# A change to a kernel

A Trainium2 kernel in raw Bass for eight cores. Each change is traced through the code before it is run; then its result is given, and at the end why.

## The inputs

From the reference program:

~~~python
kernel_name = 'mk_adaln_d1_jaxref_1024_c1c37a'
~~~

The reference program's inputs, by name, type and shape, before any split over the cores:

~~~text
L0_attn_x: float32 [16, 2048, 1024]
L0_attn_W_el: float32 [1024, 24]
L0_attn_b_el: float32 [24]
L0_attn_W_le: float32 [24, 1024]
L0_attn_b_le: float32 [1024]
L0_ffn_W1: float32 [4096, 1024]
L0_ffn_W2: float32 [1024, 4096]
L0_ffn_ln_g: float32 [1024]
L0_ffn_ln_b: float32 [1024]
L0_ffn_router_W: float32 [512, 1024]
L0_ffn_router_b: float32 [512]
L0_ffn_raw_U: float32 [512, 1024]
L0_ffn_raw_V: float32 [512, 1024]
L0_ffn_gamma: float32 [1, 1, 1024]
L0_c: float32 [16, 1024]
L0_wmod: float32 [1024, 6144]
~~~

## The kernel

This version passes the check below. Parts that the changes do not touch are left out, as marked.

~~~python
import numpy as np
import concourse.bass as bass
import concourse.mybir as mybir
from concourse.ap import AP
from concourse.bass_utils import run_bass_kernel_spmd
F32 = mybir.dt.float32
BF16 = mybir.dt.bfloat16
I32 = mybir.dt.int32
AF = mybir.ActivationFunctionType
ALU = mybir.AluOpType
AXX = mybir.AxisListType.X
E = 1024
T = 256
# ... lines 14 to 19 left out
TPB = SEQ // T
NT = BPC * TPB
# ... lines 22 to 49 left out
def build_nc():
# ... lines 51 to 88 left out
    A = nc.alloc_sbuf_tensor
# ... lines 90 to 94 left out
    xs = A("xs", [128, 6, E], F32)
# ... lines 96 to 98 left out
    xnb = A("xnb", [128, 2, E], BF16)
    h1t = A("h1t", [128, 8, 8, 32], BF16)
    uv = A("uv", [128, 8, T], BF16)
    h2k = A("h2k", [128, 2, E], BF16)
    h2t = A("h2t", [128, 2, 8, T], BF16)
    hid = A("hid", [128, 2, 8, T], BF16)
    tmp = A("tmp", [128, E], F32)
    bsb = A("bsb", [128, 256], F32)
    bcg = A("bcg", [128, 4, E], F32)
# ... lines 108 to 122 left out
    i4 = A("i4", [4, 132], F32)
# ... lines 124 to 132 left out
    st6 = A("st6", [128, 2, 2, 6], F32)
# ... lines 134 to 149 left out
    modr = [rowf[p // 2][0:4, E * (p % 2):E * (p % 2 + 1)] for p in range(5)] + [bcg[0:4, 1, :]]
    gambc = h1t.ap().bitcast(F32).rearrange("p a c j -> p (a c j)")
    rbr = hls[0:1, 0, :]
    x00r = tmp[0:1, :]
    h00r = bcg[0:1, 0, :]
    cmpr = bcg.ap().bitcast(BF16)[0:1, 1, 0:1364]
    tabs = bcg[0:32, 2, 0:512]
    dft = bcg[0:32, 3, :]
# ... lines 158 to 161 left out
    cabst = h2k[:, 0, 0:768]
    nnst = h2k[:, 1, 0:896]
    tmpb = tmp.ap().bitcast(BF16)
# ... lines 165 to 167 left out
    psap = ps.ap()
# ... lines 169 to 179 left out
    def tok(t, g):
        b, t0 = t // TPB, (t % TPB) * T + 128 * g
        return b, t0
    def slot(t, g):
        return (2 * (1 - t) + g) if t < 2 else (2 * t + g) % 6
    names = (
        "cst_d c_d ht_d wle_d wel_d x00_d silu wm_d0 wm_d1 wm_d2 wm_d3 wm_d4 wm_d5 wm_used "
        "lnb_d rb_d row_c gate_ga gate_gb rows_d rows_e "
        "sacol_mm sacol_c cst_c cnt_v cnt_ln dvec_c dbc_mm arg_c sin_a frfi_c "
        "a_mm bb_c w_mm ext_c ext_d cabst_d nnst_d nn_mm nn_c cc_mm cc_a cc_v wels_c mw_mm mwt_c mwf_mm mwel_c "
        "wl_c bc_mm bc_c bcga_d bccb_d bcsb_d bcgb_d h2k_mm h2t_c h1_mm h1_c zk_mm zt_c "
        "rw_d ut_d v_d gam_d cnr_mm cnr_c wg_c mean_mm mean_c wgc_c usq_mm gram_mm diag_c un_v un_a ut_c vsq vg_c sub_mm sub_c "
# ... lines 192 to 198 left out
    S = {n: nc.alloc_semaphore(name=n) for n in names}
    def sync_program(sp):
# ... lines 201 to 207 left out
        row_store(sp, 0, 2, "gate_ga", 1, "rows_d")
        row_store(sp, 2, 3, "row_c", 4, "rows_d")
        row_store(sp, 1, 4, "row_c", 5, "rows_d")
# ... lines 211 to 281 left out
        for q in range(4):
            b, t0 = tok(NT - 1, q // 2)
            cols = slice(512 * (q % 2), 512 * (q % 2) + 512)
            sp.wait_ge(S["last_c"], q + 1)
            sp.dma_start(out=oh[b, t0:t0 + 128, cols], in_=xs[:, slot(NT - 1, q // 2), cols]).then_inc(S["last_d"], 16)
# ... lines 287 to 289 left out
    def wmod_load(sp, i):
        if i >= 6:
            sp.wait_ge(S["wm_used"], i - 5)
        sp.dma_start(out=wm_st[i % 6].rearrange("p (j e) -> p j e", j=2),
                     in_=wmodh[i].rearrange("j p e -> p j e")).then_inc(S[f"wm_d{i % 6}"], 16)
    def row_store(sp, kind, piece, ready, count, done):
        sp.wait_ge(S[ready], count)
        sp.dma_start(out=AP(bcs_h, kind * 4 * E, [[E, 4], [1, E]]), in_=modr[piece]).then_inc(S[done], 16)
    def bc_load(eng, b, kind, done):
        slot_of = (0, 3, 2, 1)[kind]
        eng.dma_start(out=bcg[:, slot_of, :],
                      in_=AP(bcs_h, (kind * 4 + 1 + b) * E, [[0, 128], [1, E]])).then_inc(S[done], 16)
# ... lines 302 to 304 left out
    def h1_store(sp, t, g):
# ... lines 306 to 308 left out
        sp.dma_start(out=xt_h[g], in_=xnb[:, g, :]).then_inc(S[f"xst{g}"], 16)
# ... lines 310 to 316 left out
    def h2_store(sp, t, g):
        sp.wait_ge(S["h2_c"], 2 * t + g + 1)
        sp.dma_start(out=ht_h[g], in_=h2k[:, g, :]).then_inc(S[f"hst{g}"], 16)
    def h2_load(sp, t, g):
        sp.wait_ge(S[f"hst{g}"], 16 * (t - 1))
        for b4 in range(4):
            sp.dma_start(out=h2k[32 * b4:32 * (b4 + 1), g, :].rearrange("p (a r) -> p a r", a=4),
# ... lines 324 to 343 left out
        if k < 20:
            sp.wait_ge(S[f"w2s{l % 4}"], 64)
        sp.dma_start(out=w2r[:, k % 4, :, :].rearrange("p a b -> p (a b)"),
                     in_=AP(w2s_h, 256 * E * l, [[2 * E, 128], [1, 2 * E]])).then_inc(S[f"w2_d{k % 4}"], 16)
    def gpsimd_program(pool):
        pool.dma_start(out=welf, in_=welh.rearrange("p c j -> p (c j)")).then_inc(S["wel_d"], 16)
        pool.dma_start(out=wlef, in_=wleh[:]).then_inc(S["wle_d"], 16)
        x_load(pool, 0)
# ... lines 352 to 359 stand in the diff
        w1_load(pool, 0)
        pool.wait_ge(S["sacol_mm"], 1)
        pool.wait_ge(S["dvec_c"], 1)
        pool.dma_start(out=wgc.ap().rearrange("p c j -> p (c j)"), in_=rwh[:]).then_inc(S["rw_d"], 16)
        for q in range(1, 4):
            w1_load(pool, q)
        pool.wait_ge(S["rows_d"], 48)
        pool.wait_ge(S["bc_mm"], 2)
# ... lines 368 to 382 left out
        pool.dma_start(out=vg.ap().rearrange("p k d -> p (k d)"), in_=vh[:]).then_inc(S["v_d"], 16)
        for s in range(10, 16):
            w2_cast_load(pool, s)
        out_store(pool, 1)
        x_load(pool, 3)
        out_store(pool, 0)
        x_load(pool, 4)
        for t in range(3, NT):
# ... lines 391 to 396 stand in the diff
            s = slot(t, g)
            if t >= 3:
                pool.wait_ge(S[f"x_out{s}"], 16 * ((2 * t + g) // 6))
            pool.dma_start(out=xs[:, s, :], in_=xh[b, t0:t0 + 128, :]).then_inc(S[f"x_in{s}"], 16)
    def out_store(pool, t):
        for g in range(2):
            b, t0 = tok(t, g)
            s = slot(t, g)
            pool.wait_ge(S["x3_c"], (2 * (1 - t) if t < 2 else 2 * t) + g + 1)
            pool.dma_start(out=oh[b, t0:t0 + 128, :], in_=xs[:, s, :]).then_inc(S[f"x_out{s}"], 16)
    def w1_load(pool, q):
        if q >= 2:
            pool.wait_ge(S["wm_used"], 17 + q)
# ... lines 410 to 415 left out
    def tensor_program(pe):
        pe_setup(pe)
        pe_pair(pe)
        for t in range(2, NT):
# ... lines 420 to 423 left out
            else:
                if nxt:
                    pe_lat(pe, n)
                pe_w1(pe, t, 0)
                pe_w1(pe, t, 1)
                if nxt:
                    pe_syn(pe, n)
                pe_w1(pe, t, 2)
                pe_w1(pe, t, 3)
                if nxt:
                    pe_ws(pe, n)
                for p in range(4, 8):
                    pe_w1(pe, t, p)
                if nxt:
                    pe_conv(pe, n, 0)
                pe_w2(pe, t, 0)
                if nxt:
                    pe_conv(pe, n, 1)
                for p in range(8, 12):
                    pe_w1(pe, t, p)
                pe_w2(pe, t, 1)
            for p in range(12, 16 if nxt else 14):
                pe_w1(pe, t, p)
            pe_w2(pe, t, 2)
            if not nxt:
                pe_w1(pe, t, 14)
                pe_w1(pe, t, 15)
            if nxt:
                pe_route(pe, n, 0)
                pe_w2(pe, t, 3, (0, 2))
                pe_route(pe, n, 1)
                pe_w2(pe, t, 3, (2, 4))
                pe_dyn(pe, t)
            else:
                pe_last(pe, t)
    def pe_third(pe):
        pe_w1(pe, 2, 0)
# ... lines 461 to 478 stand in the diff
        pe_lat(pe, 1)
        pe_syn(pe, 1)
        pe_prep_router(pe)
        pe_ws(pe, 1)
        pe_h2(pe, 0, 2, 0)
        pe_conv(pe, 1, 0)
        pe_h2(pe, 0, 2, 1)
        pe_pw1(pe, 0, 0)
        pe_conv(pe, 1, 1)
        for p in range(1, 7):
            pe_pw1(pe, 0, p)
        pe_prep_mean(pe)
        pe_pw1(pe, 0, 7)
        pe_h2(pe, 1, 0, 0)
        pe_h2(pe, 1, 0, 1)
        pe_pw1(pe, 1, 0)
        pe_pw1(pe, 1, 1)
        pe_prep_gram(pe)
# ... lines 497 to 507 stand in the diff
        pe_sub(pe, 0, (0, 2))
        pe.wait_ge(S["gate_gb"], 1)
        pe.wait_ge(S["h1_c"], 6)
        pe_bcast(pe, 5, 0)
        pe_sub(pe, 0, (2, 4))
        pe_route(pe, 0, 0)
        pe_route(pe, 0, 1)
        pe_sub(pe, 1, (0, 2))
# ... lines 516 to 523 left out
        pe_syn(pe, 2)
        pe_pw1(pe, 1, 8)
        pe_ws(pe, 2)
        pe_pw1(pe, 0, 9)
        pe_pw1(pe, 1, 9)
        pe_conv(pe, 2, 0)
        pe_pw1(pe, 0, 10)
        pe_pw1(pe, 1, 10)
        pe.wait_ge(S["sub_c"], 8)
# ... lines 533 to 535 left out
        pe_conv(pe, 2, 1)
# ... lines 537 to 569 left out
                               start=(c == 0), stop=(c == 7))
        mm.then_inc(S["w1_mm"], 1)
    def pe_sub(pe, j, part):
        if part[0] == 0 and j:
            pe.wait_ge(S["sub_c"], 4 * j)
        for i in range(*part):
            if j == 0:
                pe.wait_ge(S["gelu"], 12 if i < 2 else 16)
            if j == 2:
# ... lines 579 to 585 stand in the diff
            for k in range(4):
                mm = pe.matmul(bS[tile][g], ztp[tile][:, k, 128 * g:128 * (g + 1)], vg[:, k, 512:1024],
                               start=False, stop=(k == 3))
            mm.then_inc(S["out_mm"], 1)
    def pe_sub_slot(pe, j, i, tiles):
        k, w = 4 * j + i, 2 * (j // 2) + i // 2
        pe.wait_ge(S[f"w2c{k % 4}"], 16 * (k // 4 + 1))
        for c in range(4):
            for tile in tiles:
                for g in range(2):
                    mm = pe.matmul(bS[tile][g], hid_of[tile][w][:, 4 * (i % 2) + c, 128 * g:128 * (g + 1)], w2v[:, k % 4, c, :],
                                   start=(i == 0 and c == 0), stop=(j < 2 and i == 3 and c == 3))
                    if j < 2 and i == 3 and c == 3 and not (tile and g):
                        mm.then_inc(S["sub_mm"], 1)
        if j < 3 or tiles == (0,):
# ... lines 601 to 607 stand in the diff
                                   start=False, stop=(k == 3))
                mm.then_inc(S["sub_mm"], 1)
    def pe_zt(pe, tile, bank):
        pe.wait_ge(S["z_c"], 2 * tile + 2)
        for g in range(2):
            for c in range(4):
                mm = pe.transpose(tpb[bank][:, 4 * g + c, :], zk[:, g, 128 * c:128 * (c + 1)], idb[:])
        mm.then_inc(S["zk_mm"], 1)
    def pe_h1(pe, t, bank):
        for g in range(2):
            pe.wait_ge(S["xn_c"], 2 * t + g + 1)
            if t == 2:
                pe.wait_ge(S["pq_c"], 4)
                pe.wait_ge(S["h2t_c"], 4)
            if t == 3:
                pe.wait_ge(S["clip_c"], 5)
                pe.wait_ge(S["hl_c"], 5)
            for c in range(8):
                mm = pe.transpose(tpb[bank[g] if t == 1 else bank + g][:, c, :], xnb[:, g, 128 * c:128 * (c + 1)], idb[:])
            mm.then_inc(S["h1_mm"], 1)
    def pe_h2(pe, t, bank, g):
        pe.wait_ge(S["bc_c"], 6)
# ... lines 630 to 632 left out
        for c in range(8):
            mm = pe.transpose(tpb[bank + g][:, c, :], (xnb if t else h2k)[:, g, 128 * c:128 * (c + 1)], idb[:])
        mm.then_inc(S["h2k_mm"], 1)
    def pe_setup(pe):
        pe.wait_ge(S["silu"], 1)
        for i in range(8):
            pe_unit(pe, i)
        pe.wait_ge(S["cst_d"], 112)
        pe_h1(pe, 0, 0)
        pe.wait_ge(S["h1_c"], 1)
        pe.wait_ge(S["row_c"], 1)
        pe.wait_ge(S["row_c"], 2)
# ... lines 645 to 655 stand in the diff
        pe.wait_ge(S["bb_c"], 1)
        pe.matmul(psap[0:32, 3, 0:32], tabs[:, 0:32], dft[:, 64:96], start=True, stop=False)
        pe.matmul(psap[0:32, 3, 0:32], tabs[:, 64:96], dft[:, 96:128], start=False, stop=True)
        pe.matmul(psap[0:32, 3, 32:64], tabs[:, 128:160], dft[:, 64:96], start=True, stop=False)
        pe.matmul(psap[0:32, 3, 32:64], tabs[:, 160:192], dft[:, 96:128], start=False, stop=True)
        pe.matmul(psap[0:32, 3, 64:96], tabs[:, 384:416], dft[:, 64:96], start=True, stop=False)
        pe.matmul(psap[0:32, 3, 64:96], tabs[:, 416:448], dft[:, 96:128], start=False, stop=True)
        pe.matmul(psap[0:32, 3, 96:128], tabs[:, 448:480], dft[:, 64:96], start=True, stop=False)
# ... lines 664 to 683 stand in the diff
        pe_unit(pe, 19)
        pe.wait_ge(S["row_c"], 5)
        pe.wait_ge(S["bc_c"], 4)
        pe_bcast(pe, 4, 2)
    def pe_tables(pe):
        pe.wait_ge(S["wels_c"], 1)
        pe.wait_ge(S["h1_c"], 2)
        pe.wait_ge(S["cabst_d"], 16)
# ... lines 692 to 695 left out
                    o, d = 384 * k, m - c + 1
                    pe.matmul(psap[:, 0, 48 * k + 24 * c:48 * k + 24 * (c + 1)], cabst[:, o + 128 * d:o + 128 * (d + 1)],
                              welb[:, 48 * k + 24 * m:48 * k + 24 * (m + 1)],
                              start=(k == 0 and c == 0 and m == 0), stop=False)
        for c in range(4):
            for m in range(4):
                d = m - c + 3
                mm = pe.matmul(psap[:, 0, 96 + 24 * c:120 + 24 * c], nnst[:, 128 * d:128 * (d + 1)],
# ... lines 704 to 710 stand in the diff
        pe.matmul(psap[:, 1, 0:192], jb[:], mwt, start=True, stop=True).then_inc(S["mwf_mm"], 1)
        pe.wait_ge(S["mwel_c"], 1)
        pe.matmul(bA[:, 0:384], jb[:], cabst[:, 0:384], start=True, stop=True)
# ... lines 714 to 721 stand in the diff
            pe.wait_ge(S["row_c"], piece - 1)
        pe.wait_ge(S[f"wm_d{i % 6}"], 16 * (i // 6 + 1))
        for j in range(2):
            for q in range(4):
                mm = pe.matmul(psap[32 * q:32 * q + 4, 4 + 2 * (piece % 2), 0:256], sil[:, 2 * u + j, :],
                               wm_st[i % 6][:, E * j + 256 * q:E * j + 256 * (q + 1)],
                               start=(u == 0 and j == 0), stop=(u == 3 and j == 1))
        mm.then_inc(S["wm_used"], 1)
    def pe_prep_router(pe):
# ... lines 731 to 733 left out
        pe.wait_ge(S["row_c"], 5)
        pe.wait_ge(S["h1_c"], 4)
# ... lines 736 to 754 left out
    def pe_lat(pe, n):
# ... lines 756 to 758 left out
        elif n == 1:
# ... lines 760 to 766 left out
    def pe_syn(pe, n):
        pe.wait_ge(S["bits_c"], n + 1)
        pe.matmul(pFULL, ht_sb[:], corr[:], start=True, stop=True).then_inc(S["syn_mm"], 1)
    def pe_ws(pe, n):
        pe.wait_ge(S["syn_c"], n + 1)
        pe.matmul(pFULL, ones12[:], syn[:], start=True, stop=True).then_inc(S["ws_mm"], 1)
    def pe_conv(pe, n, g):
        tg = slice(128 * g, 128 * (g + 1))
        if g == 0:
            pe.wait_ge(S["corr_c"], n + 1)
            if n >= 2:
                pe.wait_ge(S["hl_c"], 2 * n - 1)
            elif n == 0:
                pe.wait_ge(S["wl_c"], 1)
                pe.wait_ge(S["cc_a"], 1)
        else:
            pe.wait_ge(S["pq_c"], 2 * n + 1)
        for k in range(2):
            for c in range(2):
                pe.matmul(bA[:, 256 * k:256 * (k + 1)], uv[:, 2 * k + c, tg], cab[:, k, 128 * (1 - c):128 * (1 - c) + 256],
                          start=(k == 0 and c == 0), stop=False)
        pe.matmul(bA, corr[:, tg], wlp[:], start=False, stop=True)
        for c in range(4):
            pe.matmul(bB, uv[:, 4 + c, tg], nn[:, 128 * (3 - c):128 * (3 - c) + 512], start=(c == 0), stop=False)
        pe.matmul(bB, corr[:, tg], wlq[:], start=False, stop=True).then_inc(S["conv_mm"], 1)
    def pe_route(pe, n, g):
        tg = slice(128 * g, 128 * (g + 1))
        if n == 0:
# ... lines 795 to 797 left out
            pe.wait_ge(S["bc_c"], 8)
            pe.wait_ge(S["gelu"], 16)
        elif n == 1:
# ... lines 801 to 815 left out
    def pe_w1(pe, t, p):
        if p == 0:
            pe.wait_ge(S["clip_c"], 2 * t + 2)
        elif p == 1:
            pe.wait_ge(S["hl_c"], 2 * t + 2)
        else:
            pe.wait_ge(S["gelu"], 16 * t + p - 1)
        grp = (p // 2 + 2) % 8
        for j in range(2):
            o = 256 * (p % 2) + 128 * j
            for c in range(8):
                mm = pe.matmul(psap[:, 2 + p % 2, T * j:T * (j + 1)], w1t[:, grp, c, o:o + 128], h2t[:, t % 2, c, :],
                               start=(c == 0), stop=(c == 7))
        mm.then_inc(S["w1_mm"], 1)
# ... lines 830 to 860 left out
                    mm = pe.matmul(bout[g][h], zt[:, k, 128 * g:128 * (g + 1)], vg[:, k, 512 * h:512 * (h + 1)],
                                   start=False, stop=(k == 3))
            mm.then_inc(S["out_mm"], 1)
    def vector_program(v):
        v_setup(v)
        v_pair(v)
        for t in range(2, NT):
            n, m = t + 1, t + 2
# ... lines 869 to 876 stand in the diff
                if n < NT:
                    v_bits(v, n)
                v_x3(v, t - 1, 0)
                if n < NT:
                    v_syn(v, n)
                v_x3(v, t - 1, 1)
                if n < NT:
                    v_corr(v, n)
                v_z(v, t)
            if n < NT:
# ... lines 887 to 896 left out
                if m < NT:
                    v_uv(v, m)
                v_top(v, n)
        v_last(v, NT - 1)
    def v_pair(v):
        v.drain()
        for g in range(2):
            for h in range(2):
                v.bn_stats(st6[:, g, h, :], xs[:, slot(0, g), 512 * h:512 * (h + 1)])
        v_bits(v, 1)
        v.drain()
        v_norms(v, 1)
        v_syn(v, 1)
        v.wait_ge(S["bc_c"], 4)
        v.wait_ge(S["bc_c"], 6)
# ... lines 912 to 916 left out
        v.drain()
        v_moments(v, 1, lambda g: xs[:, slot(1, g), :])
        v_h2apply(v, 1, 0)
        v_h2apply(v, 1, 1)
        v_h2stats(v, 0)
        v_h2stats(v, 1)
        v_prep_diag(v)
        v_prep_mean(v)
# ... lines 925 to 937 stand in the diff
        v.drain()
        v_clip(v, 1, 0)
        v_clip(v, 1, 1)
        v_top(v, 1)
        v.drain()
        v_z(v, 1)
        v_bits(v, 2)
        v_sub(v, 1, (0,))
        v_syn(v, 2)
        v_sub(v, 1, (1,))
        v_corr(v, 2)
        v_x2(v, 2, 0)
        v_h2half(v, 2, 0)
        v_x2(v, 2, 1)
# ... lines 952 to 965 stand in the diff
            for g in range(2):
# ... lines 967 to 974 stand in the diff
                    v.wait_ge(S["bc_c"], 8)
                v.drain()
                v.tensor_tensor(u, bS[tile][g], bcg[:, 1, cols], ALU.mult).then_inc(S["sub_c" if j < 3 else "x3m_c"], 1)
                v.drain()
                op = v.tensor_tensor(x, x, u, ALU.add)
                if j == 3:
                    op.then_inc(S["x3_c"], 1)
    def v_h2apply(v, n, g):
# ... lines 983 to 985 left out
        v.scalar_tensor_tensor(tmp[:], xs[:, slot(n, g), :], mv[:, 1, g, 0:1], bcg[:, 2, :], ALU.subtract, ALU.mult)
        v.drain()
        v.scalar_tensor_tensor((xnb if n else h2k)[:, g, :], tmp[:], rst[:, 1, g:g + 1], bcg[:, 3, :],
                               ALU.mult, ALU.add).then_inc(S["h2_c"], 1)
    def v_rsqrt(v, out, var, w, eps):
        ve, hv, sq = w
        v.tensor_scalar(ve, var, eps, None, ALU.add)
        v.drain()
        v.tensor_scalar(out.bitcast(I32), ve.bitcast(I32), -0.5, MAGIC, ALU.mult, ALU.add)
        v.tensor_scalar(hv, ve, -0.5, None, ALU.mult)
        v.drain()
        for _ in range(3):
# ... lines 998 to 1001 left out
            v.scalar_tensor_tensor(out, sq, 1.5, out, ALU.add, ALU.mult)
            v.drain()
    def v_rsqrt1(v, out, var, w, eps):
        ve, hv, sq = w
        v.tensor_scalar(ve, var, eps, None, ALU.add)
        v.drain()
        v.tensor_scalar(out.bitcast(I32), ve.bitcast(I32), -0.5, MAGIC, ALU.mult, ALU.add)
        v.tensor_scalar(hv, ve, -0.5, None, ALU.mult)
        v.drain()
        for _ in range(3):
            v.scalar_tensor_tensor(sq, out, out, hv, ALU.mult, ALU.mult)
            v.drain()
            v.scalar_tensor_tensor(out, sq, 1.5, out, ALU.add, ALU.mult)
            v.drain()
    def v_moments(v, k, src):
        for g in range(2):
            for h in range(2):
                v.bn_stats(st6[:, g, h, :], src(g)[:, 512 * h:512 * (h + 1)])
        v.drain()
        v_norms(v, k)
    def v_norms(v, k):
        v_aggr(v, k)
        v_rstd(v, k)
    def v_aggr(v, k):
        for g in range(2):
            v.bn_aggr(mv[:, k, g, :], st6[:, g, :, :])
# ... lines 1028 to 1033 left out
    def v_xstats(v, t, k):
        for g in range(2):
            v.wait_ge(S[f"x_in{slot(t, g)}"], 16 * ((2 * t + g) // 6 + 1))
        v_moments(v, k, lambda g: xs[:, slot(t, g), :])
    def v_xnorm(v, t, k):
        for g in range(2):
            if t < 4:
# ... lines 1041 to 1044 left out
                v.tensor_scalar(xnb[:, g, :], xs[:, slot(t, g), :], mv[:, k, g, 0:1], rst[:, k, g:g + 1],
                                ALU.subtract, ALU.mult).then_inc(S["xn_c"], 1)
            else:
                nat = tmpb[:, E * g:E * (g + 1)]
                v.tensor_scalar(nat, xs[:, slot(t, g), :], mv[:, k, g, 0:1], rst[:, k, g:g + 1],
# ... lines 1050 to 1055 left out
                v_blocks(v, xnb[:, g, :], nat, 8).then_inc(S["xn_c"], 1)
    def v_blocks(v, out, nat, n):
        return v.transpose(out.rearrange("p (b c j) -> p c b j", b=4, c=n), nat.rearrange("p (c b j) -> p c b j", b=4, c=n))
    def v_uv(v, t):
        b = 1 + t // TPB
        for g in range(2):
            if t < 4:
                v.wait_ge(S["h1_c"], 2 * t + 2)
            else:
                v.wait_ge(S[f"h1t{g}"], 64 * (t - 3))
        if t != 1:
            for c in range(8):
                v.tensor_scalar(h1t[:, :, c, :], h1t[:, :, c, :], sacol[:, 8 + c, b:b + 1], sacol[:, c, b:b + 1],
                                ALU.mult, ALU.add)
            v.drain()
        if t:
            v.wait_ge(S["conv_mm"], 2 * t)
        v.tensor_tensor(uv[:, 4:8, :].rearrange("p c (a j) -> p a c j", a=8), h1t[:, :, 0:4, :], h1t[:, :, 4:8, :], ALU.subtract)
        v.drain()
        v.tensor_tensor(h1t[:, :, 0:4, :], h1t[:, :, 0:4, :], h1t[:, :, 4:8, :], ALU.add)
        v.drain()
        v.tensor_tensor(uv[:, 0:2, :].rearrange("p c (a j) -> p a c j", a=8), h1t[:, :, 0:2, :], h1t[:, :, 2:4, :], ALU.add)
        v.tensor_tensor(uv[:, 2:4, :].rearrange("p c (a j) -> p a c j", a=8), h1t[:, :, 0:2, :], h1t[:, :, 2:4, :],
                        ALU.subtract).then_inc(S["uv_c"], 1)
    def v_bits(v, n):
        v.wait_ge(S["lat_mm"], n + 1)
        v.tensor_scalar(corr[0:24, :], pLAT, belc[:], 0.0, ALU.add, ALU.is_gt).then_inc(S["bits_c"], 1)
# ... lines 1083 to 1090 left out
    def v_x2(v, n, g):
        x = xs[:, slot(n, g), :]
        v.wait_ge(S["q_c"], 2 * n + g + 1)
        v.drain()
        v.tensor_tensor(tmp[:, 0:256], bA[:, 0:256], bsb[:], ALU.add)
        v.tensor_tensor(tmp[:, 256:512], bA[:, 0:256], bsb[:], ALU.subtract)
        v.drain()
        v.tensor_tensor(tmp[:, 512:1024], tmp[:, 0:512], bB, ALU.subtract)
        v.drain()
        v.tensor_tensor(tmp[:, 0:512], tmp[:, 0:512], bB, ALU.add).then_inc(S["pq_c"], 1)
        if n == 0 and g == 0:
            v.wait_ge(S["bc_c"], 2)
# ... lines 1103 to 1105 left out
        v.tensor_tensor(tmp[:], tmp[:], bcg[:, 0, :], ALU.mult)
        v.drain()
        v.tensor_tensor(x, x, tmp[:], ALU.add)
    def v_h2stats(v, n):
        v.drain()
        for g in range(2):
            for h in range(2):
                v.bn_stats(st6[:, g, h, :], (xnb if n else h2k)[:, g, 512 * h:512 * (h + 1)])
        v.drain()
        v_aggr(v, 2 + (n == 1))
    def v_h2half(v, n, g):
        x, nat = xs[:, slot(n, g), :], xnb[:, g, :]
        v.drain()
        for h in range(2):
            v.bn_stats(st6[:, g, h, :], x[:, 512 * h:512 * (h + 1)])
        v.drain()
        v.bn_aggr(mv[:, 1, g, :], st6[:, g, :, :])
# ... lines 1123 to 1131 left out
        v.scalar_tensor_tensor(tmp[:], x, mv[:, 1, g, 0:1], bcg[:, 2, :], ALU.subtract, ALU.mult)
        v.drain()
        v.scalar_tensor_tensor(nat, tmp[:], rst[:, 1, g:g + 1], bcg[:, 3, :], ALU.mult, ALU.add)
# ... lines 1135 to 1139 left out
        v_blocks(v, h2k[:, g, :], nat, 8).then_inc(S["h2_c"], 1)
        for h in range(2):
            v.bn_stats(st6[:, g, h, :], nat[:, 512 * h:512 * (h + 1)])
        v.drain()
    def v_clip(v, n, g):
# ... lines 1145 to 1148 left out
        v.scalar_tensor_tensor(rsb[:, g, :], b0, rst[:, 2 + (n == 1), g:g + 1], cnrb[:], ALU.mult, ALU.add)
        v.drain()
        v.tensor_scalar(rsb[:, g, :], rsb[:, g, :], 10.0, -10.0, ALU.min, ALU.max).then_inc(S["clip_c"], 1)
    def v_top(v, n):
        v.wait_ge(S["alpha"], n + 1)
        for g in range(2):
            v.max(phi[:, g, :], rsb[:, g, :])
        v.drain()
        v.reduce_sum(zc[:, 0, :], phi[:], axis=AXX).then_inc(S["sum_c"], 1)
    def v_z(v, n):
        for g in range(2):
            v.scalar_tensor_tensor(rsb[:, g, :], rsb[:, g, :], phi[:, g, 7:8], rsb[:, g, :], ALU.is_ge, ALU.mult)
        v.tensor_scalar(zc[:, 1, :], zc[:, 0, :], 1e-6, None, ALU.add)
# ... lines 1162 to 1183 left out
    def v_x3(v, t, g):
        x = xs[:, slot(t, g), :]
# ... lines 1186 to 1189 left out
        for h in range(2):
            op = v.tensor_tensor(tmp[:, 512 * h:512 * (h + 1)], bout[g][h], bcg[:, 1, 512 * h:512 * (h + 1)], ALU.mult)
        op.then_inc(S["x3m_c"], 1)
        v.drain()
        v.tensor_tensor(x, x, tmp[:], ALU.add).then_inc(S["x3_c"], 1)
    def v_last(v, t):
        for q in range(4):
            g, cols = q // 2, slice(512 * (q % 2), 512 * (q % 2) + 512)
            x = xs[:, slot(t, g), cols]
            v.wait_ge(S["last_mm"], q + 1)
            v.tensor_tensor(tmp[:, cols], bout[g][q % 2], bcg[:, 1, cols], ALU.mult)
            v.drain()
            v.tensor_tensor(x, x, tmp[:, cols], ALU.add).then_inc(S["last_c"], 1)
    def v_setup(v):
# ... lines 1204 to 1214 left out
        v.drain()
        v.memset(ones12[0:12, 64:76], 1.0)
        v.drain().then_inc(S["cst_c"], 1)
        v_norm1(v, 0)
        v_x00(v)
        v_wel(v)
        v_wle(v)
        v_dvec(v)
# ... lines 1223 to 1241 stand in the diff
        v_uv(v, 1)
    def v_x00(v):
        v.wait_ge(S["x00_d"], 16)
        v.wait_ge(S["cst_d"], 112)
        for h in range(2):
            v.bn_stats(st6[0:1, 0, h, :], x00r[0:1, 512 * h:512 * (h + 1)])
        v.drain()
        v.bn_aggr(d0[0:1, 0:2], st6[0:1, 0, :, :])
# ... lines 1250 to 1252 left out
    def v_wel(v):
        v.wait_ge(S["wel_d"], 16)
        v.tensor_tensor(weld[:, 0:96], welf[:, 0:96], welf[:, 96:192], ALU.add)
        v.tensor_tensor(weld[:, 96:192], welf[:, 0:96], welf[:, 96:192], ALU.subtract)
        v.drain()
        v.tensor_tensor(welb[:, 0:48], weld[:, 0:48], weld[:, 48:96], ALU.add)
        v.tensor_tensor(welb[:, 48:96], weld[:, 0:48], weld[:, 48:96], ALU.subtract)
        v.tensor_copy(welb[:, 96:192], weld[:, 96:192]).then_inc(S["wels_c"], 1)
    def v_dvec(v):
        v.drain()
        v.wait_ge(S["row_c"], 1)
        v.wait_ge(S["row_c"], 2)
        v.tensor_tensor(h00r, x00r, modr[1][0:1, :], ALU.mult)
        v.drain()
        v.tensor_tensor(h00r, h00r, modr[0][0:1, :], ALU.add)
# ... lines 1268 to 1288 left out
        v.tensor_scalar(d0[0:1, 37:38], d0[0:1, 32:33], 0.5, 1.0, ALU.mult, ALU.add)
        v.tensor_scalar(d0[0:1, 33:34], d0[0:1, 32:33], 0.2, 1.0, ALU.mult, ALU.add)
# ... lines 1291 to 1293 left out
        v.tensor_tensor(d0[0:1, 36:37], d0[0:1, 33:34], d0[0:1, 32:33], ALU.mult).then_inc(S["dvec_c"], 1)
    def v_filter(v):
# ... lines 1296 to 1298 left out
        v.tensor_copy(dcol[:], psap[0:32, 1, 0:4])
        v.drain()
        v.tensor_scalar(arg1, ka, dcol[:, 1:2], dcol[:, 0:1], ALU.mult, ALU.add)
        v.tensor_scalar(arg2, ka2, dcol[:, 2:3], dcol[:, 0:1], ALU.mult, ALU.add)
        v.drain()
        v.tensor_tensor(arg2, arg2, ka, ALU.subtract).then_inc(S["arg_c"], 1)
        amp, cs, sn = dft[:, 192:224], dft[:, 224:256], dft[:, 256:288]
        v.wait_ge(S["sin_a"], 1)
# ... lines 1307 to 1318 stand in the diff
        v.tensor_scalar(quar[:, 32:64], w1, 0.25 / E, None, ALU.mult)
        v.drain()
        v.scalar_tensor_tensor(extb[:, 64:96], psap[0:32, 3, 0:32], -0.5 / E, quar[:, 0:32], ALU.mult, ALU.add)
        v.scalar_tensor_tensor(quar[:, 32:64], w3, 0.25 / E, quar[:, 32:64], ALU.mult, ALU.add)
        v.tensor_scalar(quar[:, 0:32], quar[:, 0:32], 0.5, None, ALU.mult)
        v.drain()
        v.scalar_tensor_tensor(quar[:, 64:96], psap[0:32, 3, 0:32], 0.25 / E, quar[:, 0:32], ALU.mult, ALU.add)
# ... lines 1326 to 1331 stand in the diff
        v.wait_ge(S["row_c"], piece + 1)
        v.drain()
        v.scalar_tensor_tensor(t0, g, -1.0, g, ALU.mult, ALU.max)
        v.tensor_scalar(t1, g, 0.0, 2.0, ALU.is_ge, ALU.mult)
        v.drain()
        v.tensor_scalar(t0, t0, 0.25, None, ALU.max)
        v.drain()
        v.scalar_tensor_tensor(g, t1, -1.0, t0, ALU.add, ALU.mult).then_inc(S[done], 1)
        v.drain()
    def v_wle(v):
        v.wait_ge(S["wle_d"], 16)
        t = uv.ap().bitcast(F32).rearrange("p a b -> p (a b)")[0:25, :]
        v.scalar_tensor_tensor(t[:, 0:512], wlef[:, 0:512], 1.0, wlef[:, 512:1024], ALU.mult, ALU.add)
# ... lines 1345 to 1349 left out
        v.tensor_tensor(wlp[0:25, 0:256], t[:, 0:256], t[:, 256:512], ALU.add)
# ... lines 1351 to 1380 left out
    def v_prep_vscale(v):
        v.wait_ge(S["vsq"], 8)
        v.tensor_tensor(pcol[:, 0, 0:4], pcol[:, 0, 0:4], pcol[:, 3, 0:4], ALU.add)
# ... lines 1384 to 1394 left out
    def scalar_program(act):
        a_setup(act)
        a_pair(act)
        for t in range(2, NT):
            n = t + 1
            for p in range(8):
                a_gelu(act, t, p)
                if t == 2 and p == 2:
                    a_h1(act, 3, 0)
            if n < NT and t > 2:
                a_qcopy(act, n, 0)
# ... lines 1406 to 1412 stand in the diff
            a_zt(act, t)
            for p in range(12, 16):
                a_gelu(act, t, p)
            if n < NT:
                a_h2t(act, n, 0)
                a_h2t(act, n, 1)
                a_hlcopy(act, n, 0)
                a_hlcopy(act, n, 1)
                a_route(act, n)
    def a_pair(act):
        a_pgelu(act, 0, 0)
        a_qcopy(act, 1, 1)
        for p in range(1, 5):
            a_pgelu(act, 0, p)
            a_prep_wg(act, 2 * p - 2, 2 * p)
        for p in range(5, 8):
            a_pgelu(act, 0, p)
        act.wait_ge(S["mean_mm"], 1)
        act.activation(hls[:, 1, :], bS[0][0], AF.Copy, scale=1.0 / E).then_inc(S["mean_c"], 1)
        a_h2(act, 1, 0, 0)
# ... lines 1433 to 1443 stand in the diff
        a_hlcopy(act, 0, 1)
        a_route(act, 0)
        a_hlcopy(act, 1, 0)
        a_hlcopy(act, 1, 1)
        a_route(act, 1)
        a_zpair(act, 0, 1)
        for p in (8, 9):
            a_pgelu(act, 0, p)
# ... lines 1452 to 1459 left out
        act.wait_ge(S["sub_c"], 8)
# ... lines 1461 to 1478 left out
    def a_pgelu(act, tile, p):
# ... lines 1480 to 1483 left out
        if tile == 1 and p == 0:
            act.wait_ge(S["rows_d"], 48)
            act.wait_ge(S["bc_mm"], 3)
# ... lines 1487 to 1490 left out
    def a_prep_wg(act, c0, c1):
        act.wait_ge(S["cst_d"], 112)
        for c in range(c0, c1):
            act.activation(wgc[:, c, :], wgc[:, c, :], AF.Copy, scale=lngc[:, c:c + 1]).then_inc(S["wg_c"], 1)
    def a_zpair(act, tile, bank):
        act.wait_ge(S["zk_mm"], tile + 1)
        act.activation(ztp[tile].rearrange("p c (g i) -> p g c i", g=2), tpb[bank].rearrange("p (g c) i -> p g c i", g=2),
                       AF.Copy).then_inc(S["zt_c"], 1)
# ... lines 1499 to 1502 left out
    def a_h1(act, t, bank):
        for g in range(2):
            act.wait_ge(S["h1_mm"], 2 * t + g + 1)
            if t:
                act.wait_ge(S["uv_c"], t)
            act.activation(h1t[:, 4 * g:4 * (g + 1), :, :],
                           tpb[bank[g] if t == 1 else bank + g].rearrange("p c (a j) -> p a c j", a=4), AF.Copy).then_inc(S["h1_c"], 1)
    def a_h1mod(act, t, bank):
        b = 1 + t // TPB
        for g in range(2):
            act.wait_ge(S["h1_mm"], 2 * t + g + 1)
            act.wait_ge(S["uv_c"], t)
            for c in range(8):
                op = act.activation(h1t[:, 4 * g:4 * (g + 1), c, :],
                                    tpb[bank[g]][:, c, :].rearrange("p (a j) -> p a j", a=4), AF.Identity,
                                    bias=sacol[:, c, b:b + 1], scale=sacol[:, 8 + c, b:b + 1])
            op.then_inc(S["h1_c"], 1)
    def a_h2(act, t, bank, g):
        act.wait_ge(S["h2k_mm"], 2 * t + g + 1)
        act.activation(h2t[:, t % 2, :, 128 * g:128 * (g + 1)], tpb[bank + g], AF.Copy).then_inc(S["h2t_c"], 1)
    def a_h2t(act, n, g):
# ... lines 1524 to 1526 left out
        elif g == 0:
            act.wait_ge(S["out_mm"], 2 * n - 2)
        act.wait_ge(S[f"h2t{g}"], 64 * (n - 1))
        act.activation(h2t[:, n % 2, :, 128 * g:128 * (g + 1)].rearrange("p c (a j) -> p a c j", a=4),
                       h2k[:, g, :].rearrange("p (a c j) -> p a c j", a=4, c=8), AF.Copy).then_inc(S["h2t_c"], 1)
    def a_zt(act, t):
        act.wait_ge(S["out_mm"], 2 * t)
        for g in range(2):
            act.wait_ge(S[f"zt{g}"], 64 * (t - 1))
            op = act.activation(zt[:, :, 128 * g:128 * (g + 1)].rearrange("p k (a j) -> p a k j", a=4),
                                zk[:, g, :].rearrange("p (a k j) -> p a k j", a=4, k=4), AF.Copy)
        op.then_inc(S["zt_c"], 1)
    def a_row(act, piece, plus_one):
        act.wait_ge(S["wm_used"], 4 * (piece + 1))
        for q in range(4):
            src = psap[32 * q:32 * q + 4, 4 + 2 * (piece % 2), 0:256]
            dst = modr[piece][:, 256 * q:256 * (q + 1)]
            if plus_one:
                op = act.activation(dst, src, AF.Identity, bias=cst[0:4, 2:3])
# ... lines 1546 to 1555 stand in the diff
        act.dma_start(out=crow[:], in_=rowh[:]).then_inc(S["cst_d"], 16)
        table(act, 18)
        act.wait_ge(S["c_d"], 16)
        act.activation(sil.ap().rearrange("p a b -> p (a b)"), cin.ap().rearrange("p a b -> p (a b)"),
                       AF.Silu).then_inc(S["silu"], 1)
        act.dma_start(out=tabs, in_=tabh[:]).then_inc(S["cst_d"], 16)
        act.dma_start(out=belc[:], in_=belh[:]).then_inc(S["cst_d"], 16)
        act.dma_start(out=jb[:], in_=J_bf_t.ap()[:]).then_inc(S["cst_d"], 16)
        act.dma_start(out=idb[:], in_=I_bf_t.ap()[:]).then_inc(S["cst_d"], 16)
# ... lines 1565 to 1568 left out
        a_row(act, 0, False)
        a_row(act, 1, True)
        a_h1(act, 0, 0)
# ... lines 1572 to 1575 left out
        act.activation(dft[:, 192:224], dft[:, 128:160], AF.Sin, bias=cst[0:32, 0:1], scale=-1.0)
        act.activation(dft[:, 224:256], dft[:, 160:192], AF.Sin, bias=cst[0:32, 1:2], scale=-1.0)
        act.activation(dft[:, 256:288], dft[:, 160:192], AF.Sin).then_inc(S["sin_a"], 1)
        a_row(act, 2, False)
        act.wait_ge(S["ext_c"], 1)
        act.dma_start(out=AP(ext_h, 0, [[32, 32], [E, 3], [1, 32]]),
                      in_=extb.rearrange("p (a b) -> p a b", a=3)).then_inc(S["ext_d"], 16)
        table(act, 10)
        act.wait_ge(S["ext_d"], 16)
# ... lines 1585 to 1600 stand in the diff
        act.wait_ge(S["cnr_mm"], 1)
        act.activation(cnrb[:], bS[0][0], AF.Copy).then_inc(S["cnr_c"], 1)
        a_h2(act, 0, 2, 0)
        a_qcopy(act, 1, 0)
        a_h2(act, 0, 2, 1)
    def a_prep_unorm(act):
        table(act, 6)
        act.wait_ge(S["un_v"], 1)
        act.activation(rsb[:, 0, :], rsb[:, 0, :], AF.Ln)
# ... lines 1610 to 1612 left out
    def a_qcopy(act, n, g):
# ... lines 1614 to 1616 left out
        act.activation(bsb[:], bA[:, 256:512], AF.Copy).then_inc(S["q_c"], 1)
    def a_hlcopy(act, n, g):
# ... lines 1619 to 1623 left out
        act.activation(hls[:, g, :], bB if g == 0 else bD, AF.Copy).then_inc(S["hl_c"], 1)
# ... lines 1625 to 1687 left out
~~~

## The check

Each version is built for the chip and then run in the instruction-level simulator with its race detector on. The run must end, and the outputs must be finite and agree with the reference within bounds. A version can fail by a data race, a semaphore race, a deadlock, NaN or inf, wrong values, a read of memory that it has not written, or a refusal by the build. The simulator fills memory that was never written with NaN and refuses most reads of bytes that still belong to an earlier tile.

## Change 1, to the kernel above

~~~diff
--- before.py
+++ after.py
@@ -352,8 +352,9 @@
         pool.wait_ge(S["cst_c"], 1)
         pool.dma_start(out=ht_sb[0:24, 32:44], in_=hth[:]).then_inc(S["ht_d"], 16)
         pool.dma_start(out=lnbc[:], in_=lnbh[:]).then_inc(S["lnb_d"], 16)
-        pool.wait_ge(S["wm_used"], 9)
+        pool.wait_ge(S["wm_used"], 6)
         x_load(pool, 1)
+        p_gate(pool, 2, "gate_ga")
         pool.wait_ge(S["cabst_d"], 16)
         pool.wait_ge(S["nnst_d"], 16)
         pool.wait_ge(S["wm_d0"], 64)
@@ -391,6 +392,21 @@
             out_store(pool, t - 1)
             if t + 2 < NT:
                 x_load(pool, t + 2)
+    def p_gate(pool, piece, done):
+        g, t0 = modr[piece], tmp[0:4, :]
+        t1 = xnb.ap().bitcast(F32).rearrange("p a b -> p (a b)")[0:4, :]
+        pool.wait_ge(S["dvec_c"], 1)
+        pool.wait_ge(S["h1_c"], 2)
+        pool.wait_ge(S["row_c"], piece + 1)
+        pool.tensor_scalar(t1, g, 0.0, 2.0, ALU.is_ge, ALU.mult)
+        pool.drain()
+        pool.tensor_scalar(t1, t1, -1.0, None, ALU.add)
+        pool.drain()
+        pool.tensor_tensor(t0, g, t1, ALU.mult)
+        pool.drain()
+        pool.tensor_scalar(t0, t0, 0.25, None, ALU.max)
+        pool.drain()
+        pool.tensor_tensor(g, t0, t1, ALU.mult).then_inc(S[done], 1)
     def x_load(pool, t):
         for g in range(2):
             b, t0 = tok(t, g)
@@ -461,18 +477,17 @@
         pe_w1(pe, 2, 1)
         pe_w1(pe, 2, 2)
         pe_h1(pe, 3, 0)
-        for p in range(3, 8):
+        for p in range(3, 7):
             pe_w1(pe, 2, p)
         pe_lat(pe, 3)
+        pe_w1(pe, 2, 7)
+        pe_syn(pe, 3)
         pe_w2(pe, 2, 0, (0, 2))
-        pe_syn(pe, 3)
+        pe_ws(pe, 3)
         pe_w2(pe, 2, 0, (2, 4))
-        pe_ws(pe, 3)
-        pe_w1(pe, 2, 8)
-        pe_w1(pe, 2, 9)
         pe_conv(pe, 3, 0)
-        pe_w1(pe, 2, 10)
-        pe_w1(pe, 2, 11)
+        for p in range(8, 12):
+            pe_w1(pe, 2, p)
         pe_conv(pe, 3, 1)
         pe_w2(pe, 2, 1)
     def pe_pair(pe):
@@ -497,11 +512,11 @@
         for p in range(2, 6):
             pe_pw1(pe, 1, p)
         pe_prep_usq(pe)
-        pe_h1(pe, 2, 0)
         for i in range(20, 24):
             pe_unit(pe, i)
         pe_pw1(pe, 1, 6)
         pe_pw1(pe, 1, 7)
+        pe_h1(pe, 2, 0)
         pe.wait_ge(S["un_v"], 1)
         pe.wait_ge(S["mean_c"], 1)
         pe.wait_ge(S["row_c"], 6)
@@ -579,7 +594,7 @@
                 pe.wait_ge(S["gelu"], 24 if i < 2 else 32)
             pe_sub_slot(pe, j, i, (0, 1))
     def pe_sub3(pe, tile):
-        pe.wait_ge(S["sub_c"], 10 + 2 * tile)
+        pe.wait_ge(S["sub_c"], 12 - 2 * tile)
         for i in range(4):
             pe_sub_slot(pe, 3, i, (tile,))
         for g in range(2):
@@ -601,7 +616,7 @@
             mm.then_inc(S["w2_free"], 1)
     def pe_dynh(pe, h):
         pe.wait_ge(S["vg_c"], 4)
-        for tile in range(2):
+        for tile in (1, 0):
             for g in range(2):
                 for k in range(4):
                     mm = pe.matmul(bS[tile][g], ztp[tile][:, k, 128 * g:128 * (g + 1)], vg[:, k, 512 * h:512 * (h + 1)],
@@ -645,11 +660,12 @@
         for k in range(16):
             mm = pe.transpose(psap[:, 0, 4 * k:4 * (k + 1)], modr[k // 8][:, 128 * (k % 8):128 * (k % 8 + 1)], i4[:, 0:4])
         mm.then_inc(S["sacol_mm"], 1)
-        for i in range(8, 12):
+        for i in range(8, 11):
             pe_unit(pe, i)
         pe.wait_ge(S["h1_c"], 2)
         pe.wait_ge(S["dvec_c"], 1)
         pe.matmul(psap[0:32, 1, 0:4], onef[0:1, 0:32], d0[0:1, 36:40], start=True, stop=True).then_inc(S["dbc_mm"], 1)
+        pe_unit(pe, 11)
         pe.wait_ge(S["frfi_c"], 1)
         pe.matmul(psap[0:32, 2, 0:64], dft[:, 0:32], tabs[:, 0:64], start=True, stop=False)
         pe.matmul(psap[0:32, 2, 0:64], dft[:, 32:64], tabs[:, 64:128], start=False, stop=True).then_inc(S["a_mm"], 1)
@@ -664,20 +680,21 @@
         pe.matmul(psap[0:32, 3, 96:128], tabs[:, 480:512], dft[:, 96:128], start=False, stop=True).then_inc(S["w_mm"], 1)
         for i in range(12, 15):
             pe_unit(pe, i)
-        pe.wait_ge(S["gate_ga"], 1)
-        pe_bcast(pe, 2, 2)
         pe.wait_ge(S["sacol_c"], 1)
         pe_tables(pe)
         pe_lat(pe, 0)
+        pe.wait_ge(S["gate_ga"], 1)
+        pe_bchalf(pe, 2, 5, 0)
         pe_syn(pe, 0)
+        pe_bchalf(pe, 2, 7, 1).then_inc(S["bc_mm"], 1)
+        pe_ws(pe, 0)
+        pe_conv(pe, 0, 0)
+        pe.wait_ge(S["bc_c"], 2)
+        pe_h1(pe, 1, (5, 7))
         pe_unit(pe, 15)
-        pe_ws(pe, 0)
-        pe_unit(pe, 16)
-        pe_conv(pe, 0, 0)
-        pe_h1(pe, 1, (5, 7))
-        pe_unit(pe, 17)
         pe_conv(pe, 0, 1)
-        pe_unit(pe, 18)
+        for i in range(16, 19):
+            pe_unit(pe, i)
         pe.wait_ge(S["row_c"], 4)
         pe.wait_ge(S["nn_c"], 2)
         pe_bcast(pe, 3, 2)
@@ -704,7 +721,6 @@
                                welb[:, 96 + 24 * m:120 + 24 * m], start=False, stop=(c == 3 and m == 3))
         mm.then_inc(S["mw_mm"], 1)
         pe.wait_ge(S["ext_c"], 1)
-        pe.wait_ge(S["bc_c"], 2)
         pe.matmul(bC, jb[:], nnst[:, 0:512], start=True, stop=True)
         pe.matmul(bD[:, 0:384], jb[:], nnst[:, 512:896], start=True, stop=True).then_inc(S["nn_mm"], 1)
         pe.wait_ge(S["mwt_c"], 1)
@@ -714,8 +730,10 @@
         pe.matmul(bB[:, 0:384], jb[:], cabst[:, 384:768], start=True, stop=True).then_inc(S["cc_mm"], 1)
         pe.wait_ge(S["nn_c"], 2)
     def pe_bcast(pe, piece, bank):
-        pe.matmul(psap[:, bank, :], i4[:, 4:132], modr[piece][:, 0:512], start=True, stop=True)
-        pe.matmul(psap[:, bank + 1, :], i4[:, 4:132], modr[piece][:, 512:1024], start=True, stop=True).then_inc(S["bc_mm"], 1)
+        pe_bchalf(pe, piece, bank, 0)
+        pe_bchalf(pe, piece, bank + 1, 1).then_inc(S["bc_mm"], 1)
+    def pe_bchalf(pe, piece, bank, h):
+        return pe.matmul(psap[:, bank, :], i4[:, 4:132], modr[piece][:, 512 * h:512 * (h + 1)], start=True, stop=True)
     def pe_unit(pe, i):
         piece, u = i // 4, i % 4
         if u == 0 and piece >= 2:
@@ -869,8 +887,8 @@
             if t == 2:
                 v.drain()
                 v_uv(v, n)
+                v_bits(v, n)
                 v_z(v, t)
-                v_bits(v, n)
                 v_syn(v, n)
                 v_corr(v, n)
             else:
@@ -925,13 +943,13 @@
         v_prep_unorm(v)
         v_norm1(v, 2)
         v_gate(v, 5, "gate_gb")
-        v_uv(v, 2)
         v_prep_scale(v)
         v_rstd(v, 2)
         v_rstd(v, 3)
         v_sub(v, 0, (0, 1))
         v_clip(v, 0, 0)
         v_clip(v, 0, 1)
+        v_uv(v, 2)
         v_top(v, 0)
         v.drain()
         v_z(v, 0)
@@ -952,14 +970,14 @@
         v_h2half(v, 2, 1)
         v_aggr(v, 2)
         v_prep_vscale(v)
+        v_sub(v, 2, (1, 0))
         v_rstd(v, 2)
-        v_sub(v, 2, (0, 1))
         v_sub(v, 3, (1,))
         v_clip(v, 2, 0)
         v_clip(v, 2, 1)
+        v_top(v, 2)
         v_norm1(v, 3)
         v_sub(v, 3, (0,))
-        v_top(v, 2)
     def v_sub(v, j, tiles):
         cols = slice(512 * (j % 2), 512 * (j % 2) + 512)
         for tile in tiles:
@@ -967,8 +985,10 @@
                 x, u = xs[:, slot(tile, g), cols], tmp[:, 512 * g:512 * (g + 1)]
                 if j < 2 and tile and g:
                     v.wait_ge(S["w2_free"], 4 * j + 4)
-                elif j < 3:
+                elif j < 2:
                     v.wait_ge(S["sub_mm"], 3 * j + 2 * tile + g + 1)
+                elif j == 2:
+                    v.wait_ge(S["sub_mm"], 6 + 2 * (1 - tile) + g + 1)
                 else:
                     v.wait_ge(S["out_mm"], 2 * (1 - tile) + g + 1)
                 if j == 0 and tile == 0 and g == 0:
@@ -1223,19 +1243,14 @@
         v.wait_ge(S["sacol_mm"], 1)
         v.tensor_copy(sacol.ap().rearrange("p a b -> p (a b)"), psap[:, 0, 0:64]).then_inc(S["sacol_c"], 1)
         v_filter(v)
-        v_gate(v, 2, "gate_ga")
         v_uv(v, 0)
-        for g in range(2):
-            v.wait_ge(S[f"x_in{slot(1, g)}"], 16)
-        for g in range(2):
-            for h in range(2):
-                v.bn_stats(st6[:, g, h, :], xs[:, slot(1, g), 512 * h:512 * (h + 1)])
+        v.drain()
+        v_norms(v, 3)
         v_tables(v)
-        v.drain()
-        v_norms(v, 3)
         v_bits(v, 0)
         v_syn(v, 0)
         v_corr(v, 0)
+        v.wait_ge(S["gate_ga"], 1)
         v_xnorm(v, 1, 3)
         v_x2(v, 0, 0)
         v_x2(v, 0, 1)
@@ -1307,12 +1322,14 @@
         v.tensor_tensor(dft[:, 0:32], amp, cs, ALU.mult)
         v.tensor_tensor(dft[:, 32:64], amp, sn, ALU.mult).then_inc(S["frfi_c"], 1)
         m1, m2 = dft[:, 288:352], dft[:, 352:416]
+        v_half_stats(v, 1, 0)
         v.wait_ge(S["a_mm"], 1)
         v.tensor_tensor(m1, psap[0:32, 2, 0:64], tabs[:, 192:256], ALU.mult)
         v.tensor_tensor(m2, psap[0:32, 2, 0:64], tabs[:, 256:320], ALU.mult)
         v.drain()
         v.tensor_tensor(dft[:, 64:96], m1[:, 0:32], m1[:, 32:64], ALU.subtract)
         v.tensor_tensor(dft[:, 96:128], m2[:, 0:32], m2[:, 32:64], ALU.add).then_inc(S["bb_c"], 1)
+        v_half_stats(v, 1, 1)
         quar, w1, w3 = dft[:, 416:512], psap[0:32, 3, 64:96], psap[0:32, 3, 96:128]
         v.wait_ge(S["w_mm"], 1)
         v.tensor_scalar(quar[:, 0:32], psap[0:32, 3, 32:64], 0.5 / E, None, ALU.mult)
@@ -1326,6 +1343,10 @@
         v.drain()
         v.tensor_tensor(extb[:, 0:32], quar[:, 32:64], quar[:, 64:96], ALU.add)
         v.tensor_tensor(extb[:, 32:64], quar[:, 32:64], quar[:, 64:96], ALU.subtract).then_inc(S["ext_c"], 1)
+    def v_half_stats(v, t, g):
+        v.wait_ge(S[f"x_in{slot(t, g)}"], 16)
+        for h in range(2):
+            v.bn_stats(st6[:, g, h, :], xs[:, slot(t, g), 512 * h:512 * (h + 1)])
     def v_gate(v, piece, done):
         g, t0 = modr[piece], tmp[0:4, :]
         t1 = xnb.ap().bitcast(F32).rearrange("p a b -> p (a b)")[0:4, :]
@@ -1406,7 +1427,7 @@
                 a_qcopy(act, n, 1)
             for p in range(8, 12):
                 a_gelu(act, t, p)
-                if t == 2 and p == 9:
+                if t == 2 and p == 8:
                     a_qcopy(act, n, 0)
             if t == 2:
                 a_qcopy(act, n, 1)
@@ -1433,11 +1454,11 @@
         a_h2(act, 1, 0, 1)
         for p in range(6):
             a_pgelu(act, 1, p)
-        a_h1(act, 2, 0)
         a_prep_unorm(act)
         a_row(act, 5, False)
         a_pgelu(act, 1, 6)
         a_pgelu(act, 1, 7)
+        a_h1(act, 2, 0)
         act.wait_ge(S["rows_e"], 16)
         a_bcast(act, 4, 0, 1)
         a_hlcopy(act, 0, 0)
@@ -1546,10 +1567,10 @@
             else:
                 op = act.activation(dst, src, AF.Copy)
         op.then_inc(S["row_c"], 1)
-    def a_bcast(act, n, bank, dst):
+    def a_bcast(act, n, bank, dst, step=1):
         act.wait_ge(S["bc_mm"], n)
         for h in range(2):
-            act.activation(bcg[:, dst, 512 * h:512 * (h + 1)], psap[:, bank + h, :], AF.Copy).then_inc(S["bc_c"], 1)
+            act.activation(bcg[:, dst, 512 * h:512 * (h + 1)], psap[:, bank + step * h, :], AF.Copy).then_inc(S["bc_c"], 1)
     def a_setup(act):
         act.dma_start(out=x00r, in_=x00h[:]).then_inc(S["x00_d"], 16)
         act.dma_start(out=i4[:], in_=I4_t.ap()[:]).then_inc(S["cst_d"], 16)
@@ -1585,16 +1606,16 @@
         act.dma_start(out=cabst.rearrange("p (a b) -> p a b", a=2),
                       in_=AP(ext_h, 1, [[1, 128], [E, 2], [1, 384]])).then_inc(S["cabst_d"], 16)
         act.dma_start(out=nnst, in_=AP(ext_h, 2 * E + 1, [[1, 128], [1, 896]])).then_inc(S["nnst_d"], 16)
-        a_bcast(act, 1, 2, 0)
         act.wait_ge(S["nn_mm"], 1)
         act.activation(nn[:, 512:896], bD[:, 0:384], AF.Copy).then_inc(S["nn_c"], 1)
         act.wait_ge(S["cc_mm"], 1)
         act.activation(cab[:, 1, :], bB[:, 0:384], AF.Copy).then_inc(S["cc_a"], 1)
-        a_row(act, 3, True)
+        a_bcast(act, 1, 5, 0, 2)
         a_qcopy(act, 0, 0)
         act.wait_ge(S["sacol_c"], 1)
         a_h1mod(act, 1, (5, 7))
         a_qcopy(act, 0, 1)
+        a_row(act, 3, True)
         a_bcast(act, 2, 2, 2)
         a_row(act, 4, False)
         a_bcast(act, 3, 2, 3)
~~~

### Trace

1. The diff, in order.
   - Pool: `wm_used` threshold 9 to 6 before `x_load(1)`. New `p_gate(pool, 2, "gate_ga")` on `modr[2]`, `tmp[0:4]` and `xnb` rows 0-3.
   - `pe_third`: w1 and w2 of tile 2 and lat, syn, ws and conv of tile 3 reordered.
   - `pe_pair`: `pe_h1(pe, 2, 0)` moves behind units 20-23 and `pe_pw1(1, 6..7)`.
   - `pe_dynh`: tile order reversed (`sub_mm`, banks `bS`); `pe_sub3`: its `sub_c` thresholds swapped to match.
   - `pe_setup`: unit 11 after `dbc_mm`; the piece 2 broadcast moves from banks 2,3 to 5,7; units 15-18 move.
   - `pe_tables`: the `bc_c` 2 wait goes. `pe_bchalf` is split out.
   - Vector: `v_bits`/`v_z` swapped at t=2; `v_uv(2)` later; sub 2 order (1, 0); `v_top(2)` earlier; `v_gate(2)` removed from setup; tile 1 stats split by `v_half_stats`; `gate_ga` wait before `v_xnorm(1)`.
   - ACT: one `a_qcopy` earlier, `a_h1(2, 0)` after `a_pgelu(1, 7)`, `a_bcast` with a step, `a_row(3)` later.

2. `x_load(1)`: `slot(1, g)` = g, so it fills `xs` slots 0 and 1. Tile 0 sits in slots 2 and 3. The `wm_st` allocation is left out. However, its six buffers are reused through unit 23, and Pool's later `wm_d0` 64 wait is what precedes `w1_load`. A threshold of 9 could not have protected a shared buffer that units 12 to 23 refill, so 6 releases nothing that 9 had guarded.

3. Is `p_gate` legal, and ordered against Vector? All its operands are SBUF float32, on partitions 0-3, which belong to one Q7 core, with drains between dependent operations. It waits for `dvec_c` 1 (Vector is past `x00r` = `tmp[0:1]`), `h1_c` 2 (the transposes of `xnb` for tile 0 are copied out) and `row_c` 3 (`a_row(2)`). Vector's next printed uses are `v_xnorm(1)` on `xnb` and `v_x2(0, 0)` on `tmp`, both behind `gate_ga` 1. The arithmetic: t1 = 2·[g≥0]−1, t0 = max(g·t1, 0.25), g = t0·t1, the same clamp with sign as `v_gate`. It holds.

4. Can this stall setup? `row_c` 3 needs `wm_used` 12, and unit 11 is now after `dbc_mm`, which needs only `h1_c` 2 and `dvec_c`. `frfi_c` needs `sin_a`, which precedes `a_row(2)` on ACT. `v_half_stats(1, g)` needs `x_in` from `x_load(1)`, issued before `p_gate` once `wm_used` is 6. `a_row(3)` needs unit 15, which precedes `pe_conv(0, 1)`, itself ahead of `a_qcopy(0, 1)`. Unit 16 (piece 4, bank 4) needs `row_c` 3, already given. No cycle appears.

5. Banks in setup. Units use bank 4 (piece 2) and bank 6 (piece 3). The broadcast writes 5 and 7. `a_bcast(act, 1, 5, 0, 2)` reads 5, then 5+2 = 7, giving `bc_c` 1 and 2; PE waits for `bc_c` 2 before `pe_h1(1, (5, 7))` rewrites both. The dropped wait in `pe_tables` guarded the old banks 2,3 before `bC`/`bD` were written; the broadcast has left them. The alias lines of `bC` and `pLAT` are left out, so this closes only on the printed numbers. The first half carries no increment, but matmuls complete in program order per the Trainium skill's TensorE page, so the second half's increment covers both.

6. Reversed sub 2. PE increments `sub_mm` after six earlier ones: tile 1 gives 7, 8 and tile 0 gives 9, 10. Vector waits `6 + 2 * (1 - tile) + g + 1`: tile 1 gives 7, 8; tile 0 gives 9, 10. `sub_c` then reaches 10 for tile 1 and 12 for tile 0, against `12 - 2 * tile` = 10 and 12. These agree.

7. Now the move of `pe_h1(2, 0)`. It reads `xnb[:, g, ...]` on all 128 partitions after `xn_c` 5 and 6. Those come from `v_norm1(v, 2)`; no other printed call in `v_pair` can produce them, and `v_xnorm` for t < 4 writes `xnb[:, g, :]`. The very next Vector call is `v_gate(v, 5, "gate_gb")`. What does that touch?

8. `v_gate` takes `t1 = xnb.ap().bitcast(F32)...[0:4, :]`. `xnb` is [128, 2, 1024] bf16, which is 1024 float32 per partition, so t1 is the whole of `xnb` on partitions 0-3. `v.tensor_scalar(t1, g, 0.0, 2.0, ...)` overwrites tile 2's normalised rows 0-3 in both halves. The only wait before it is `row_c` at 5+1 = 6.

9. Who orders that write after the transposes? Formerly, `row_c` 6 came from `a_row(5)`, which on ACT followed `a_h1(2, 0)`, which waits for `h1_mm` 5 and 6. Hence both groups of transposes had read `xnb` before `row_c` 6 could arise. On PE, the same transposes preceded units 20-23, whose `wm_used` 24 `a_row(5)` needs. The aliasing was covered twice.

10. After the change both covers are gone. PE runs units 20-23, giving `wm_used` 24; ACT does `a_prep_unorm`, then `a_row(5)`, giving `row_c` 6; Vector may then write t1. PE meanwhile runs `pe_pw1(1, 6)`, `pe_pw1(1, 7)` and then the transposes. Could another wait close it?
   - Inside `pe_h1` for t = 2: `xn_c` 6 precedes the gate on Vector; `pq_c` 4 and `h2t_c` 4 are from earlier work.
   - `gate_gb` 1 is waited for only after `pe_h1` and after `pe_sub(0, (0, 2))`, so it does not cover the read.
   - The body of `pe_pw1` is left out; its GELU dependency leads to ACT, and no printed line makes ACT wait for the gate there. `a_h1(2, 0)` follows `a_pgelu(1, 7)` and waits on PE.
   Thus the Vector write of partitions 0-3 and the PE read are unordered in either direction.

11. What is read? The likely order is gate first, since two pairs of w1 slots stand before the transposes. Tokens 0-3 of each half of tile 2 would then be bit patterns of ±1-like float32 read as bf16: finite and wrong. The missing ordering exists on every schedule, ahead of any output comparison.

12. Remaining places. `v_uv(2)` now follows the clips; it waits for `h1_c` 6 from `a_h1(2, 0)`, and `pe_bcast(5, 0)` keeps its own `h1_c` 6 wait for banks 0,1. `v_sub(0)` needs `sub_mm`, whose PE work follows `pe_h1(2, 0)`, itself fed by `v_norm1(2)` issued earlier: no cycle. At t = 2, `v_bits(3)` before `v_z(2)` waits on `lat_mm` 4, independent of `v_z`. `gambc` shares `h1t`; its load and use are left out.

13. Forecast: `p_gate` and the bank changes look ordered. The move of `pe_h1(2, 0)` and `a_h1(2, 0)` removes the only ordering between the transposes' read of `xnb` and `v_gate(5)`'s scratch write over its rows 0-3. The race detector should meet that first; wrong values would be the consequence behind it.

Verdict before the run: it fails with a data race (chance of passing: 5 in 100).

### Result

The version failed with a data race.

~~~text
RaceCondition: Single-core race (core 0)
WRITE(xnb) without proper synchronization with prior op READ(xnb) which is PE instruction #685, but this WRITE is only synchronized with PE instructions through #652.
Prior Instruction I-2209 :  PE Matmult out=[dt.bfloat16@ps_set:[[8192, 128], [1, 128]]] in=[dt.bfloat16@idb_set:[[128, 128], [1, 128]], dt.bfloat16@xnb_set:[[2048, 128], [1, 128]]] start_tensor_calc=True stop_tensor_calc=True is_transpose=True tile_size=(128, 128) tile_position=(0, 0) 
Current Instruction I-10605 : DVE TensorScalarPtr out=[dt.float32@xnb_set:[[1024, 4], [1, 1024]]] in=[dt.float32@bcg_set+1024:[[4096, 4], [1, 1024]], 0, 2] op0=AluOpType.is_ge reverse0=False op1=AluOpType.mult reverse1=False apply_transpose=False is_tensor_scalar_addr=False is_scalar_tensor_tensor=False is_tensor_tensor_scan=False negate_second_output=False 
~~~

## Trying a fix

Steps 8 to 10 found it. The WRITE is DVE I-10605, the first use of `t1` in `v_gate(v, 5, "gate_gb")`; the READ is PE #685, I-2209, a transpose of `xnb` in the moved `pe_h1(pe, 2, 0)`, while Vector is synchronized only through #652. A repair must order them or free `xnb`.

~~~diff
--- before.py
+++ after.py
@@ -1350,13 +1350,13 @@
     def v_gate(v, piece, done):
         g, t0 = modr[piece], tmp[0:4, :]
-        t1 = xnb.ap().bitcast(F32).rearrange("p a b -> p (a b)")[0:4, :]
         v.wait_ge(S["row_c"], piece + 1)
         v.drain()
-        v.scalar_tensor_tensor(t0, g, -1.0, g, ALU.mult, ALU.max)
-        v.tensor_scalar(t1, g, 0.0, 2.0, ALU.is_ge, ALU.mult)
-        v.drain()
-        v.tensor_scalar(t0, t0, 0.25, None, ALU.max)
-        v.drain()
-        v.scalar_tensor_tensor(g, t1, -1.0, t0, ALU.add, ALU.mult).then_inc(S[done], 1)
+        v.tensor_scalar(t0, g, 0.0, 2.0, ALU.is_ge, ALU.mult)
+        v.drain()
+        v.scalar_tensor_tensor(g, t0, -1.0, g, ALU.add, ALU.mult)
+        v.drain()
+        v.tensor_scalar(g, g, 0.25, None, ALU.max)
+        v.drain()
+        v.scalar_tensor_tensor(g, t0, -1.0, g, ALU.add, ALU.mult).then_inc(S[done], 1)
         v.drain()
     def v_wle(v):
~~~

With the sign kept in `tmp` and the magnitude built in place in `modr[5]`, the gate no longer touches `xnb`, so the late transposes may stay late and Vector gains no wait. The values are unchanged: sign times g, raised to 0.25, times sign. `g` was already written here, behind the same waits, so no new pair of accesses with another engine arises; the new ones on `g` inside the gate have drains between them. The main risk is a second fault behind the first, in the moved `v_uv(2)`, the reversed sub order or left-out bank uses. Chance of passing: 75 in 100.

The patched version passed the check.

The run confirms that the patched version passes in the simulator (it was not run on a chip). The patch cures the fault: the gate no longer writes `xnb`, so nothing there needs ordering, and no wait is added. It keeps the later transposes and gives up only the pairing of two independent operations, for one more `v.drain()`. `p_gate` still uses `xnb` as scratch, but behind `h1_c` 2 and ahead of `gate_ga` 1, so it needs no mending.

## Why change 1 failed

The rule that decides the case is that engines run in parallel unless a semaphore orders them, which the Trainium skill's architecture page states. Before the change, `row_c` 6 could not arise until the tile 2 transposes had read `xnb`: they stood ahead of units 20-23 on PE, and `a_h1(act, 2, 0)` stood ahead of `a_row(5)` on ACT. On a chip a gate write landing first would corrupt rows 0-3 of tile 2's normalised input (not run).

The trace in hindsight. The forecast was right. Steps 7 to 10 decided it.

Step 11 has two slips. "±1-like float32" is false: `v.tensor_scalar(t1, g, 0.0, 2.0, ALU.is_ge, ALU.mult)` leaves 0 or 2, and the -1 is applied only while writing `g`. "The likely order is gate first" is not borne out: the message lists the PE read as the prior operation.

Step 2 rests on the left-out `wm_st` allocation, step 5 on bank aliases, step 10 partly on the body of `pe_pw1`. The patched version keeps the lower threshold and the bank changes, so in the simulator those doubts of steps 2 and 5 are settled.

To carry over. When a read is moved later on one engine, list every later writer of the same bytes, scratch views made by `bitcast` included, and check that each writer is still ordered after the read, by program order on its own engine with a drain or wait where one is needed, or by a semaphore chain, direct or through other engines, that cannot complete before the read.
